# A change to a kernel

A Trainium2 kernel in raw Bass. Each change is traced through the code before it is run; then its result is given, and at the end why.

## The inputs

The reference program's inputs, by name, type and shape:

~~~text
x: float32 [8, 256, 128]
ctx_1024: float32 [8, 256, 128]
g_xattn: float32 [2]
g_ffn: float32 [2]
L0_xattn_Wq: float32 [128, 128]
L0_xattn_bq: float32 [128]
L0_xattn_Wk: float32 [128, 128]
L0_xattn_bk: float32 [128]
L0_xattn_Wv: float32 [128, 128]
L0_xattn_bv: float32 [128]
L0_xattn_Wo: float32 [128, 128]
L0_xattn_bo: float32 [128]
L0_ffn_integration_weight: float32 [128]
L0_ffn_mu: float32 [128]
L0_ffn_router_w1: float32 [128, 32]
L0_ffn_router_b1: float32 [32]
L0_ffn_router_w2: float32 [32, 8]
L0_ffn_router_b2: float32 [8]
L0_ffn_halt_w1: float32 [128, 32]
L0_ffn_halt_b1: float32 [32]
L0_ffn_halt_w2: float32 [32, 1]
L0_ffn_halt_b2: float32 [1]
L0_ffn_expert_w1: float32 [8, 256, 64]
L0_ffn_expert_b1: float32 [8, 64]
L0_ffn_expert_w2: float32 [8, 64, 384]
L0_ffn_expert_b2: float32 [8, 384]
L0_ffn_shared_w1: float32 [256, 64]
L0_ffn_shared_b1: float32 [64]
L0_ffn_shared_w2: float32 [64, 384]
L0_ffn_shared_b2: float32 [384]
L0_ffn_shared_weight: float32 []
L0_ffn_refine_w1: float32 [128, 256]
L0_ffn_refine_b1: float32 [256]
L0_ffn_refine_w2: float32 [256, 128]
L0_ffn_refine_b2: float32 [128]
L1_ffn_Wr: float32 [128, 8]
L1_ffn_br: float32 [8]
L1_ffn_W1: float32 [8, 128, 512]
L1_ffn_b1: float32 [8, 512]
L1_ffn_W2: float32 [8, 128, 512]
L1_ffn_b2: float32 [8, 512]
L1_ffn_W3: float32 [8, 512, 128]
L1_ffn_b3: float32 [8, 128]
~~~

## The kernel

This version passes the check below. Parts that the changes do not touch are left out, as marked.

~~~python
# ... lines 1 to 3 stand in the diff
F32 = mybir.dt.float32
F32R = mybir.dt.float32r
BF16 = mybir.dt.bfloat16
U32 = mybir.dt.uint32
U16 = mybir.dt.uint16
I32 = mybir.dt.int32
F8 = mybir.dt.float8e4
ALU = mybir.AluOpType
ACT = mybir.ActivationFunctionType
AX = mybir.AxisListType
B, S, D = 8, 256, 128
T = B * S
P = 128
NT = T // P
CH = 512
NC = T // CH
TC = CH // P
BC = CH // S
H, HD = 16, 8
PAIRS = H // 2
# ... lines 24 to 29 stand in the diff
EPS = 1e-5
E = 8
# ... lines 32 to 35 left out
ONE_BF16 = 0x3F80
# ... lines 37 to 39 left out
SLOTS = (E - 1) * REGION + BLOCKS * P
ROW = D + 2
WCOLS = 2 * FF + MT * D + 2 * MT
# ... lines 43 to 48 stand in the diff
        self.engine, self.semaphore, self.n = engine, semaphore, 0
    def then(self, instruction):
        instruction.then_inc(self.semaphore, 1)
        self.n += 1
    def wait(self):
        self.engine.wait_ge(self.semaphore, self.n)
def flamingo(nc, a, out):
    ctx = ExitStack()
    with ctx:
        def sb(name, shape, dt=F32):
            return ctx.enter_context(nc.sbuf_tensor(name, shape, dt))
        def sem(name):
            return ctx.enter_context(nc.semaphore(name))
        x = sb("x", [P, NT, D])
        xn = sb("xn", [P, NT, D])
        xT = sb("xT", [P, T])
        ident = sb("ident", [P, P])
        identb = sb("identb", [P, P], BF16)
        stats = sb("stats", [P, NT, 6])
        meanvar = sb("meanvar", [P, NT, 2])
        rstd = sb("rstd", [P, NT])
        minus_half = sb("minus_half", [P, NT])
# ... lines 71 to 78 stand in the diff
        ew2 = sb("ew2", [P, 4, 3 * D])
        eb2 = sb("eb2", [P, 3 * D])
        choice_rows = sb("choice_rows", [P, 6])
        eb2_parts = sb("eb2_parts", [P, 2, 3 * D], BF16)
        eb2_rows = sb("eb2_rows", [P, 2, 3 * D], BF16)
        sw1 = sb("sw1", [P, 2, 96])
        sb1 = sb("sb1", [96, 1])
# ... lines 86 to 90 left out
        shared_w = sb("shared_w", [P, 4])
        iota24 = sb("iota24", [P, 24])
        fw1 = sb("fw1", [P, 2 * D])
        fb1 = sb("fb1", [P, 2])
# ... lines 95 to 100 stand in the diff
        ctxT = sa("ctxT", [P, T])
# ... lines 102 to 125 left out
        def sm(name, shape, dt=F32):
            return stage_b.enter_context(nc.sbuf_tensor(name, shape, dt))
        hidden = sm("hidden", [P, 2, 4, NC, CH])
        hidden_end = nc.sbuf_base
        chosen = sm("chosen", [P, 2, 4, NC, CH], F8)
        shared_h = sm("shared_h", [96, NC, CH])
        soft = sm("soft", [P, 3, 2, CH])
        v = sm("v", [P, NC, CH])
        weight = sm("weight", [P, 2, NC, CH])
        sig_g = sm("sig_g", [P, 3, CH])
        sig_a = sm("sig_a", [P, 3, CH])
        halt = sm("halt", [P, CH])
        unmasked = sm("unmasked", [P, 2, CH])
# ... lines 139 to 156 stand in the diff
            return stage_c.enter_context(nc.sbuf_tensor(name, shape, dt))
        ctxT2 = sc("ctxT2", [P, T])
        ctxm = sc("ctxm", [P, NT, D])
# ... lines 160 to 169 left out
        before, ones = route_b[:, 0:P], route_b[:, P:2 * P]
# ... lines 171 to 212 left out
        psum = ctx.enter_context(nc.psum_tensor("psum", [P, 8, CH], F32))
        bank = [psum[:, i, :] for i in range(8)]
# ... lines 215 to 217 left out
        slots = [("max", 0, 0), ("max", 0, 1)]
# ... lines 219 to 232 left out
        xn_ready = sem("xn_ready")
        xT_psum = sem("xT_psum")
        xT_ready = sem("xT_ready")
# ... lines 236 to 243 left out
        v_aug_ready = sem("v_aug_ready")
        s1_ready = sem("s1_ready")
        max_done = sem("max_done")
# ... lines 247 to 249 left out
        exp_done = sem("exp_done")
# ... lines 251 to 253 left out
        x1_ready = sem("x1_ready")
        dve_step = sem("dve_step")
        pool_step = sem("pool_step")
        out_done = sem("out_done")
# ... lines 258 to 264 stand in the diff
        gap_ready = sem("gap_ready")
        exp_gap_ready = sem("exp_gap_ready")
# ... lines 267 to 273 stand in the diff
        weight_ready = sem("weight_ready")
        hidden_psum = sem("hidden_psum")
        gelu_done = sem("gelu_done")
        masked_first = sem("masked_first")
        masked_second = sem("masked_second")
# ... lines 279 to 284 left out
        state_ready = sem("state_ready")
# ... lines 286 to 330 left out
        back_in = [sem(f"back_in{c}") for c in range(NC)]
# ... lines 332 to 338 stand in the diff
            return slice(c * CH, (c + 1) * CH)
        ROUTE_AT = (5, 7)
# ... lines 341 to 346 stand in the diff
        def _(sp):
            xv = a["x"].rearrange("(t p) f -> p t f", p=P)
            sp.dma_start(x[:, 0:TC, :], xv[:, 0:TC, :]).then_inc(x_in[0], 16)
            for dst, src in ((ident, a["ident"]), (wqT, a["wqT"]), (wkT, a["wkT"]), (wvT, a["wvT"])):
                sp.dma_start(dst[:], src).then_inc(consts_in, 16)
            sp.dma_start(ctxT[:], a["ctxT"]).then_inc(ctx_in, 16)
            for c in range(1, NC):
                sp.dma_start(x[:, c * TC:(c + 1) * TC, :], xv[:, c * TC:(c + 1) * TC, :]).then_inc(x_in[c], 16)
            for dst, src in ((rw1, "rw1"), (rw2, "rw2"), (rb1, "rb1"), (ew1, "ew1"), (eb1, "eb1"), (ew2, "ew2"), (eb2, "eb2"),
                             (choice_rows, "choice_rows"), (sw1, "sw1"), (sb1, "sb1"), (sw2, "sw2"), (sb2, "sb2"), (hw2, "hw2"),
                             (mu, "mu"), (iota24, "iota24"), (fw1, "fw1"), (fb1, "fb1"), (fw2, "fw2")):
                sp.dma_start(dst[:], a[src]).then_inc(weights_in, 16)
# ... lines 359 to 364 stand in the diff
                sp.wait_ge(parts_ready, c + 1)
                pc = parts[:, c]
                for s, r0, r1, lo in ((0, 0, 3, 0), (0, 3, 4, 2), (0, 4, 6, 1)):
                    sp.dma_start(stacked[s, :, r0:r1, chunk(c)], pc[:, s, lo:lo + r1 - r0, :]).then_inc(stacked_out[c], 16)
                for r0, r1, part in ((0, 3, 2), (3, 5, 1), (5, 6, 0)):
                    sp.dma_start(stacked[1, :, r0:r1, chunk(c)],
                                 pc[:, 1, part:part + 1, :].to_broadcast([P, r1 - r0, CH])).then_inc(stacked_out[c], 16)
            def stack_in(c):
                sp.wait_ge(stacked_out[c], 96)
                for h in range(2):
                    rows = slice(64 * h, 64 * h + ROWS)
# ... lines 376 to 399 left out
            for b in range(3, B):
# ... lines 401 to 408 stand in the diff
            sp.dma_start(ctxT2[:], a["ctxT"]).then_inc(ctx2_in, 16)
            cv = a["ctx"].rearrange("(t p) f -> p t f", p=P)
            for c in range(NC):
                sp.dma_start(ctxm[:, c * TC:(c + 1) * TC, :], cv[:, c * TC:(c + 1) * TC, :]).then_inc(ctx2_in, 16)
# ... lines 413 to 454 left out
        def _(pool):
# ... lines 456 to 476 left out
            def add_output_bias():
                pool.wait_ge(bo_gated, 1)
                pool.wait_ge(parts_ready, NC)
                for c in range(NC):
                    pool.wait_ge(xn_ready, c + 1)
                    xc = x[:, c * TC:(c + 1) * TC, :]
# ... lines 483 to 488 stand in the diff
                    steps.wait()
                    for k in range(2):
                        rows = choice_rows[:, 3 * k + i:3 * k + i + 1]
# ... lines 492 to 505 left out
            for b in range(B):
# ... lines 507 to 510 left out
                for s in range(2):
                    dst = v_aug[:, b % BC].rearrange("p k (g a j) c -> p (k g) a j c", a=2, j=4)
                    src = v_all[:, 2 * b:2 * b + 2].rearrange("p t (g a j) d -> p (t g) a j d", a=2, j=4)
                    nc.gpsimd.tensor_copy(dst[:, :, s, :, 16 * s:16 * s + HD], src[:, :, s]).then_inc(v_aug_ready, 1)
# ... lines 515 to 517 left out
                if b > BC and b % BC == 0:
# ... lines 519 to 540 stand in the diff
                pool.wait_ge(weighed, c + 1)
                pool.wait_ge(second_rows, c + 1)
                pool.wait_ge(xn_ready, 3 * NC + c + 1)
# ... lines 544 to 562 left out
        def _(act):
# ... lines 564 to 568 left out
            for c in range(NC):
                act.wait_ge(xT_psum, c + 1)
                nc.scalar.copy(xT[:, chunk(c)], bank[4 * (c % 2)][:]).then_inc(xT_ready, 1)
                act.wait_ge(qkv_psum, c + 1)
                for s in range(2):
                    if c >= 1:
                        act.wait_ge(qk_used, 2 * (c - 1) + s + 1)
# ... lines 576 to 581 stand in the diff
                    if b:
                        act.wait_ge(max_rows_in[h], 64 * b)
                    nc.scalar.copy(maxT[:, h, :], s2[n % 2].bitcast(BF16)[0:16, 0:S]).then_inc(exp_done, 1)
                else:
                    g = GROUPS * b + h // 4
                    if h % 4 == 0 and g >= 2:
# ... lines 588 to 623 stand in the diff
            def softplus(it, c):
# ... lines 625 to 631 left out
            def sigmoids(it, c):
                n = NC * it + c
                if n:
                    act.wait_ge(state_ready, n)
# ... lines 636 to 638 left out
                for i, (dst, bias) in enumerate(outs):
                    w = gate_use(it, c) + i
# ... lines 641 to 648 stand in the diff
                    sigmoids(it, c)
            for c in range(NC):
                for m in range(2):
# ... lines 652 to 654 left out
                    nc.scalar.activation(w2t[:, m, :], bank[m][:], ACT.Gelu, bias=fb1[:, m:m + 1]).then_inc(refine_h_ready, 1)
# ... lines 656 to 708 left out
        def _(dve):
            steps = Chain(dve, dve_step)
            def layer_norm_stats(c):
                for t in range(c * TC, (c + 1) * TC):
                    steps.then(nc.vector.bn_stats(stats[:, t, :], x[:, t, :]))
                steps.wait()
                for t in range(c * TC, (c + 1) * TC):
                    last = nc.vector.bn_aggr(meanvar[:, t, :], stats[:, t, :])
                last.then_inc(stats_ready, 1)
            def layer_norm_apply(c, n):
                dve.wait_ge(rstd_ready, n)
                for t in range(c * TC, (c + 1) * TC):
                    last = nc.vector.tensor_scalar(xn[:, t, :], x[:, t, :], meanvar[:, t, 0:1], rstd[:, t:t + 1],
                                                   ALU.subtract, ALU.mult)
                last.then_inc(xn_ready, 1)
# ... lines 724 to 798 left out
            for b in range(B):
                for p in range(PAIRS):
# ... lines 801 to 804 left out
                    if b > 1 and b % BC == 1:
# ... lines 806 to 863 stand in the diff
                    dve.wait_ge(soft_psum, u + 1)
                    nc.vector.tensor_scalar(soft[:, k, c % 2, :], bank[2 + u % 3][:], sb2[:, 1:2] if k == 0 else 0.0, CAP,
                                            ALU.add, ALU.min).then_inc(capped_ready, 1)
# ... lines 867 to 877 left out
# ... lines 878 to 883 stand in the diff
            def first_step(c):
                s = [soft[:, k, c % 2, :] for k in range(3)]
                t = [w1t[:, k, :] for k in range(3)]
# ... lines 887 to 912 left out
            def second_step(c):
# ... lines 914 to 935 left out
# ... lines 936 to 943 stand in the diff
# ... lines 944 to 1089 left out
        def _(pe):
# ... lines 1091 to 1151 left out
            def keep_busy(dst, times, first=False):
                for _ in range(times):
                    nc.tensor.matmul(dst, identb[:], parts[:, 0, 0, 0, 0:S], start=first, stop=False, skip_group_check=True)
            def project(b):
                pe.wait_ge(attn_ready, b + 1)
                for q in range(2):
                    for half in range(2):
# ... lines 1159 to 1164 stand in the diff
# ... lines 1165 to 1171 left out
            for b in range(B):
                for h in range(H):
# ... lines 1174 to 1178 left out
                    if h in PAIR_AFTER:
                        n = PAIRS * b + LEAD + PAIR_AFTER.index(h)
                        if n < B * PAIRS:
                            if n % (BC * PAIRS) == 0:
                                pe.wait_ge(stacks_in[n // (BC * PAIRS)], 64)
                            if b and h in FILL:
                                if h == 0 and b >= 2:
                                    pe.wait_ge(x1_ready, b - 1)
                                keep_busy(o[b % 2][:, S:2 * S], FILL[h])
                            scores_by_query(n // PAIRS, n % PAIRS)
                    if b == B - 2 and 8 <= h <= 12:
# ... lines 1190 to 1265 stand in the diff
                    return nc.tensor.matmul(dst, sw2[:, cols], shared_h[:, c, :], start=True, stop=True)
                nc.tensor.matmul(dst, eb2_rows[:, k - 1, cols], routeT[:, c, :], start=True, stop=False)
# ... lines 1268 to 1270 left out
            def soft_parts(it, c):
# ... lines 1272 to 1274 left out
                pe.wait_ge(masked_second, 4 * n + 4)
# ... lines 1276 to 1279 left out
                    controller(bank[2 + u % 3][:], k, 1, c).then_inc(soft_psum, 1)
            def gate_parts(it, c):
                for i in range(7 if it else 4):
                    w = gate_use(it, c) + i
                    if w >= 3:
                        pe.wait_ge(sigmoid_done, w - 2)
                    dst = bank[5 + w % 3][:]
                    if i == 0:
                        last = nc.tensor.matmul(dst, hw2[:], shared_h[:, c, :], start=True, stop=True)
                    else:
# ... lines 1290 to 1297 stand in the diff
            pe.wait_ge(fb2_ready, 1)
            for c in range(NC):
                pe.wait_ge(state_ready, NC + c + 1)
# ... lines 1301 to 1313 left out
                last.then_inc(refined_psum, 1)
# ... lines 1315 to 1321 stand in the diff
            pe.wait_ge(refine_h_ready, 2 * NC)
            def rows_to_columns(c):
                pe.wait_ge(xn_ready, 3 * NC + c + 1)
                if c:
                    pe.wait_ge(xT_ready, 3 * NC + c)
# ... lines 1327 to 1339 left out
            def route_ranks(c):
# ... lines 1341 to 1344 left out
                at = RANK_AT + c * GR * E
# ... lines 1346 to 1447 left out
def lay_out(i, np):
    x = i["x"].reshape(T, D)
    context = i["ctx_1024"].reshape(T, D)
    wo = np.zeros((4, 2, 16, 2, D), np.float32)
    wo[:, :, :HD] = i["L0_xattn_Wo"].reshape(D, 2, 2, 4, HD).transpose(3, 2, 4, 1, 0)
# ... lines 1453 to 1459 stand in the diff
            choice_rows[32 * k + E * r:32 * k + E * r + E, 3 * k + r] = 1
# ... lines 1461 to 1467 stand in the diff
    sw2 = np.zeros((96, 3 * D), np.float32)
# ... lines 1469 to 1471 left out
    slots = np.zeros((SLOTS, ROW), np.float32)
# ... lines 1473 to 1478 left out
    route_b[:, P:] = ONE_BF16
    seen0 = np.ascontiguousarray(np.broadcast_to((REGION // P * e8).astype(np.float32).view(np.uint32) >> 16, (P, E))).astype(np.uint16)
# ... lines 1481 to 1487 stand in the diff
        "sw1": sw1, "sb1": np.concatenate([f["shared_b1"], f["halt_b1"]])[:, None], "sw2": sw2,
        "sb2": f["shared_b2"].reshape(3, P).T, "hw2": hw2, "hb2": f["halt_b2"], "mu": f["mu"][:, None],
        "shared_w": f["shared_weight"].reshape(1), "iota24": np.broadcast_to(np.tile(np.arange(E, dtype=np.float32), 3), (P, 24)),
# ... lines 1491 to 1525 left out
~~~

## The check

Each version is built for the chip and then run in the instruction-level simulator with its race detector on. The run must end, and the outputs must be finite and agree with the reference within bounds. A version can fail by a data race, a semaphore race, a deadlock, NaN or inf, wrong values, a read of memory that it has not written, or a refusal by the build. The simulator fills memory that was never written with NaN and refuses most reads of bytes that still belong to an earlier tile.

## Change 1, to the kernel above

~~~diff
--- before.py
+++ after.py
@@ -1,3 +1,4 @@
+import math
 from contextlib import ExitStack
 import concourse.bass as bass
 from concourse import mybir
@@ -24,6 +25,7 @@
 GROUPS = H // 4
 PAIR_AFTER = (0, 2, 4, 6, 8, 10, 12, 14)
 MAXIMA_AFTER = (1, 9)
+COPY_AFTER = (6, 7, 13)
 FILL = {0: 3, 2: 1, 4: 1, 6: 1, 8: 4, 10: 3, 12: 2}
 LEAD = PAIRS + 4
 ROWS = 6 * HD
@@ -43,6 +45,7 @@
 B1_AT, B2_AT, W3_AT = 2 * FF, 2 * FF + MT, 2 * FF + 2 * MT
 W_BUFS, X_BUFS = 4, 8
 AHEAD = 3
+L = NC - 1
 GR = 2 * TC
 class Chain:
     def __init__(self, engine, semaphore):
@@ -71,8 +74,8 @@
         gates = sb("gates", [P, 4])
         tg = sb("tg", [P, 4])
         rw1 = sb("rw1", [P, 32])
-        rw2 = sb("rw2", [32, E])
-        rb1 = sb("rb1", [32, 1])
+        rw2 = sb("rw2", [P, E])
+        rb1 = sb("rb1", [P, 1])
         rb2 = sb("rb2", [P, E])
         ew1 = sb("ew1", [P, 2, E * HID])
         eb1 = sb("eb1", [P, 4])
@@ -95,6 +98,9 @@
         fw2 = sb("fw2", [P, 2, D])
         iw = sb("iw", [P, D])
         fb2 = sb("fb2", [P, D])
+        choice_sel = sb("choice_sel", [P, 2, 4, P], BF16)
+        weight_sel = sb("weight_sel", [P, 2, P], BF16)
+        euler = sb("euler", [P, 8])
         stage_a = ctx.enter_context(ExitStack())
         def sa(name, shape, dt=F32):
             return stage_a.enter_context(nc.sbuf_tensor(name, shape, dt))
@@ -139,18 +145,15 @@
         routeT = sm("routeT", [P, NC, CH], BF16)
         w1t = sm("w1t", [P, 3, CH])
         w2t = sm("w2t", [P, 2, CH])
-        hf = hidden[:].rearrange("p k j c n -> p (k j c n)")
-        route = hf[:, 0:2048].rearrange("p (t n) -> p t n", n=P)
-        routeT32 = hf[:, 2048:4096].rearrange("p (c n) -> p c n", n=CH)
-        router_h = hf[0:32, 4096:6144].rearrange("p (c n) -> p c n", n=CH)
-        logits = hf[:, 6144:6272].rearrange("p (t n) -> p t n", n=E)
-        top = hf[:, 6272:6400].rearrange("p (t n) -> p t n", n=E)
-        top_at = hf[:, 6400:6528].rearrange("p (t n) -> p t n", n=E).bitcast(U32)
-        top_atf = hf[:, 6528:6560].rearrange("p (t n) -> p t n", n=2)
-        gap = hf[:, 6560:6576]
-        w_first = hf[:, 6576:6592]
-        choice_sel = hf[:, 6656:6656 + 512].bitcast(BF16).rearrange("p (k j n) -> p k j n", k=2, j=4)
-        weight_sel = hf[:, 7168:7168 + 256].rearrange("p (k n) -> p k n", k=2)
+        logits = sm("logits", [P, NT, E])
+        top = sm("top", [P, NT, E])
+        top_at = sm("top_at", [P, NT, E], U32)
+        top_atf = sm("top_atf", [P, NT, 2])
+        gap = sm("gap", [P, NT])
+        exp_gap = sm("exp_gap", [P, NT])
+        shares1 = sm("shares1", [P, NT, 2])
+        router_h = w1t[:, 0, :]
+        route = w1t[:, 1:3, :].rearrange("p a n -> p (a n)").bitcast(BF16).rearrange("p (t n) -> p t n", n=P)
         stage_b.close()
         stage_c = ExitStack()
         def sc(name, shape, dt=F32):
@@ -258,7 +261,7 @@
         weights_in = sem("weights_in")
         route_zero = sem("route_zero")
         eb2_ready = sem("eb2_ready")
-        selectors_in = sem("selectors_in")
+        logits_read = sem("logits_read")
         router_psum = sem("router_psum")
         router_h_ready = sem("router_h_ready")
         logits_psum = sem("logits_psum")
@@ -267,7 +270,7 @@
         route_ready = sem("route_ready")
         routeT_psum = sem("routeT_psum")
         routeT_ready = sem("routeT_ready")
-        routeT32_ready = sem("routeT32_ready")
+        chosen_odd_ready = sem("chosen_odd_ready")
         chosen_psum = sem("chosen_psum")
         chosen_ready = sem("chosen_ready")
         weight_psum = sem("weight_psum")
@@ -332,7 +335,7 @@
         added = sem("added")
         fb2_ready = sem("fb2_ready")
         N_CONSTS = 9
-        N_WEIGHTS = 23
+        N_WEIGHTS = 25
         N_SMALL2 = 8
         block = ctx.enter_context(nc.Block())
         def chunk(c):
@@ -341,6 +344,27 @@
         RANK_AT = NT * E
         TOTAL_AT = RANK_AT + NC * GR * E
         READS = tuple((step, c) for c in range(NC) for step in ("choose", "slots"))
+        routing = [("logits", 0, 0), ("logits", L, 0)]
+        for c in range(NC):
+            routing += [("routeT", c, 0)] + [("chosen", c, i) for i in range(8)] + [("weight", c, k) for k in range(2)]
+        def routing_bank(name, c, i=0):
+            return bank[5 + routing.index((name, c, i)) % 3]
+        def by_scalar(c, i):
+            return c == 0 or i % 2 == 0
+        def last_read(name, c, i=0):
+            n = routing.index((name, c, i))
+            if n < 3:
+                return ((exp_done, len(slots)), (x1_ready, B - 1), (x1_ready, B))[n]
+            was, d, j = routing[n - 3]
+            if was == "logits":
+                return logits_read, L if d == 0 else NC
+            if was == "routeT":
+                return routeT_ready, d + 1
+            if was == "weight":
+                return weight_ready, 2 * d + j + 1
+            if by_scalar(d, j):
+                return chosen_ready, j + 1 if d == 0 else 8 + 4 * (d - 1) + j // 2 + 1
+            return chosen_odd_ready, 4 * (d - 1) + j // 2 + 1
         def gate_use(it, c):
             return (4 + 3 * it) * c + 4 * NC * it
         @block.sync
@@ -359,6 +383,8 @@
             for dst, src in ((rb2, "rb2"), (hb2, "hb2"), (iw, "iw"), (fb2, "fb2")):
                 sp.dma_start(dst[:], a[src].partition_broadcast(P)).then_inc(weights_in, 16)
             sp.dma_start(shared_w[:, 0:1], a["shared_w"].partition_broadcast(P)).then_inc(weights_in, 16)
+            sp.dma_start(choice_sel[:].bitcast(U16), a["choice_sel"]).then_inc(weights_in, 16)
+            sp.dma_start(weight_sel[:].bitcast(U16), a["weight_sel"]).then_inc(weights_in, 16)
             for h in range(2):
                 sp.dma_start(ks[64 * h + ROWS:64 * h + ROWS + 2, :, :].bitcast(U16), a["key_ones"].rearrange("r (p n) -> r p n", p=PAIRS)).then_inc(key_ones, 16)
             def stack_out(c):
@@ -401,8 +427,6 @@
                 place_maxima(b, 0)
                 place_maxima(b, 1)
             sp.wait_ge(x1_ready, B)
-            sp.dma_start(choice_sel.bitcast(U16), a["choice_sel"]).then_inc(selectors_in, 16)
-            sp.dma_start(weight_sel, a["weight_sel"]).then_inc(selectors_in, 16)
             sp.dma_start(sorted_x.rearrange("(a b) f -> a (b f)", a=16 * (SLOTS // P)),
                          a["slots"].rearrange("(a b) f -> a (b f)", a=16 * (SLOTS // P))).then_inc(slots_cleared, 16)
             sp.wait_ge(gate_psum, gate_use(1, NC))
@@ -483,6 +507,11 @@
                     nc.gpsimd.tensor_tensor(xc, xc, bo[:].rearrange("p (o f) -> p o f", o=1).to_broadcast([P, TC, D]), ALU.add).then_inc(xb_ready, 1)
             def scale_weights():
                 pool.wait_ge(weights_in, 16 * N_WEIGHTS)
+                nc.gpsimd.memset(route, 0.0).then_inc(route_zero, 1)
+                steps.then(nc.gpsimd.memset(euler[:, 0:4], math.e))
+                steps.then(nc.gpsimd.memset(euler[:, 4:8], 1.0 / math.e))
+                steps.wait()
+                steps.then(nc.gpsimd.tensor_tensor(shared_w[:, 1:2], euler[:, 4:5], shared_w[:, 0:1], ALU.pow))
                 for i in range(3):
                     part = eb2_parts[:, 0, :]
                     steps.then(nc.gpsimd.tensor_copy(part, eb2[:]))
@@ -519,22 +548,29 @@
                     rstd_of_chunk(1, b // BC - 2)
             rstd_of_chunk(1, NC - 2)
             rstd_of_chunk(1, NC - 1)
-            pool.wait_ge(xn_ready, 2 * NC)
-            nc.gpsimd.memset(route, 0.0).then_inc(route_zero, 1)
+            for c in range(NC):
+                pool.wait_ge(gap_ready, c + 1)
+                tc = slice(c * TC, (c + 1) * TC)
+                nc.gpsimd.tensor_tensor(exp_gap[:, tc], euler[:, 0:TC], gap[:, tc], ALU.pow).then_inc(exp_gap_ready, 1)
+            for c in range(NC):
+                pool.wait_ge(chosen_ready, 8 + 4 * c)
+                pool.wait_ge(chosen_odd_ready, 4 * c)
+                for j in range(4):
+                    pool.wait_ge(masked_first, 4 * c + j + 1)
+                    h1 = hidden[:, 1, j, c, :]
+                    nc.gpsimd.tensor_tensor(h1, h1, chosen[:, 1, j, c, :], ALU.mult).then_inc(masked_second, 1)
             for c in range(NC):
                 pool.wait_ge(xn_ready, NC + c + 1)
                 pool.wait_ge(xT_psum, NC + c + 1)
                 pool.wait_ge(fb2_ready, 1)
                 xc = xn[:, c * TC:(c + 1) * TC, :]
                 steps.then(nc.gpsimd.tensor_tensor(xc, xc, fb2[:].rearrange("p (o f) -> p o f", o=1).to_broadcast([P, TC, D]), ALU.add))
-            pool.wait_ge(chosen_ready, 16)
-            for it in range(2):
-                for c in range(NC):
-                    n = it * NC + c
-                    for j in range(4):
-                        e = 4 * n + j
-                        pool.wait_ge(gelu_done, 5 * n + j + 1)
-                        nc.gpsimd.tensor_tensor(hidden[:, 1, j, c, :], unmasked[:, e % 2, :], chosen[:, 1, j, c, :], ALU.mult).then_inc(masked_second, 1)
+            for c in range(NC):
+                n = NC + c
+                for j in range(4):
+                    e = 4 * n + j
+                    pool.wait_ge(gelu_done, 5 * n + j + 1)
+                    nc.gpsimd.tensor_tensor(hidden[:, 1, j, c, :], unmasked[:, e % 2, :], chosen[:, 1, j, c, :], ALU.mult).then_inc(masked_second, 1)
             rstd_of(2)
             def send_rows(c, groups):
                 pool.wait_ge(slots_ready, c + 1)
@@ -576,6 +612,10 @@
                     ps = bank[4 * (c % 2) + 1 + s]
                     nc.scalar.activation(qk[:, s, :], ps[:], ACT.Identity, bias=qk_bias[:, s:s + 1]).then_inc(qk_high, 1)
                     nc.scalar.activation(parts[:, c, s, 2, :], ps[:], ACT.Identity, bias=qk_bias[:, s:s + 1]).then_inc(qk_high, 1)
+            def copy_columns(c):
+                act.wait_ge(xT_psum, NC + c + 1)
+                act.wait_ge(v_aug_ready, 4 * (c + 1))
+                nc.scalar.copy(xT[:, chunk(c)], bank[min(c, 2)][:]).then_inc(xT_ready, 1)
             for n, (what, b, h) in enumerate(slots):
                 act.wait_ge(s2_ready, n + 1)
                 if what == "max":
@@ -588,36 +628,55 @@
                         act.wait_ge(pv_done, g - 1)
                     nc.scalar.activation(probs[:, g % 2, h % 4, :, :], s2[n % 2].rearrange("p (k q) -> p k q", k=2), ACT.Exp,
                                          scale=float(HD) ** -0.5).then_inc(exp_done, 1)
+                    if b == B - 1 and h in COPY_AFTER:
+                        copy_columns(COPY_AFTER.index(h))
             act.wait_ge(weights_in, 16 * N_WEIGHTS)
-            for c in range(NC):
-                act.wait_ge(xT_psum, NC + c + 1)
-                nc.scalar.copy(xT[:, chunk(c)], bank[c][:]).then_inc(xT_ready, 1)
-            act.wait_ge(x1_ready, B)
-            for c in range(NC):
-                act.wait_ge(router_psum, c + 1)
-                nc.scalar.activation(router_h[:, c, :], bank[4 + c % 2][0:32, :], ACT.Gelu, bias=rb1[:, 0:1]).then_inc(router_h_ready, 1)
-            nc.scalar.activation(shared_w[:, 1:2], shared_w[:, 0:1], ACT.Exp, scale=-1.0)
-            act.wait_ge(gap_ready, 1)
-            nc.scalar.activation(w_first, gap, ACT.Exp).then_inc(exp_gap_ready, 1)
-            for c in range(NC):
-                act.wait_ge(routeT32_ready, c + 1)
-                nc.scalar.copy(routeT[:, c, :], routeT32[:, c, :]).then_inc(routeT_ready, 1)
-            for n in range(0, 8 * NC, 2):
-                k, j, c = n % 8 // 4, n % 4, n // 8
-                act.wait_ge(chosen_psum, n + 1)
-                nc.scalar.activation(chosen[:, k, j, c, :], bank[4 + n % 4][:], ACT.Copy, saturate=False).then_inc(chosen_ready, 1)
-            for n in range(2 * NC):
-                act.wait_ge(weight_psum, n + 1)
-                nc.scalar.copy(weight[:, n % 2, n // 2, :], bank[n % 4][:]).then_inc(weight_ready, 1)
             steps = Chain(act, act_step)
-            def gelus(it, c):
-                n = NC * it + c
+            def first_gelu(c, j):
+                m = 5 * c + j
+                act.wait_ge(hidden_psum, m + 1)
+                if j < 4:
+                    nc.scalar.activation(hidden[:, 1, j, c, :], bank[m % 2][:], ACT.Gelu, bias=eb1[:, j:j + 1]).then_inc(gelu_done, 1)
+                else:
+                    nc.scalar.activation(shared_h[:, c, :], bank[m % 2][0:96, :], ACT.Gelu, bias=sb1[:, 0:1]).then_inc(gelu_done, 1)
+            def router_gelu(rows, n):
+                act.wait_ge(router_psum, n)
+                nc.scalar.activation(router_h[rows, :], bank[3][rows, :], ACT.Gelu, bias=rb1[rows, 0:1]).then_inc(router_h_ready, 1)
+            def copy_route(c):
+                act.wait_ge(routeT_psum, c + 1)
+                nc.scalar.copy(routeT[:, c, :], routing_bank("routeT", c).bitcast(BF16)[:, 0:CH]).then_inc(routeT_ready, 1)
+            def keep_choice(c, i):
+                act.wait_ge(chosen_psum, 8 * c + i + 1)
+                nc.scalar.activation(chosen[:, i // 4, i % 4, c, :], routing_bank("chosen", c, i), ACT.Copy, saturate=False).then_inc(chosen_ready, 1)
+            def keep_weights(c):
+                for k in range(2):
+                    act.wait_ge(weight_psum, 2 * c + k + 1)
+                    nc.scalar.copy(weight[:, k, c, :], routing_bank("weight", c, k)).then_inc(weight_ready, 1)
+            router_gelu(slice(0, 32 * L), L)
+            for j in range(5):
+                first_gelu(0, j)
+            first_gelu(1, 0)
+            first_gelu(1, 1)
+            copy_columns(L)
+            first_gelu(1, 2)
+            router_gelu(slice(32 * L, P), NC)
+            first_gelu(1, 3)
+            first_gelu(1, 4)
+            for c in range(NC):
+                copy_route(c)
+                for i in range(8):
+                    if by_scalar(c, i):
+                        keep_choice(c, i)
+                    if c + 2 < NC and i < 5:
+                        first_gelu(c + 2, i)
+                keep_weights(c)
+            def gelus(c):
+                n = NC + c
                 for j in range(4):
                     e = 4 * n + j
                     act.wait_ge(hidden_psum, 5 * n + j + 1)
-                    if e >= 2:
-                        act.wait_ge(masked_first, e - 1)
-                        act.wait_ge(masked_second, e - 1)
+                    act.wait_ge(masked_first, e - 1)
+                    act.wait_ge(masked_second, e - 1)
                     nc.scalar.activation(unmasked[:, e % 2, :], bank[(5 * n + j) % 2][:], ACT.Gelu, bias=eb1[:, j:j + 1]).then_inc(gelu_done, 1)
                 act.wait_ge(hidden_psum, 5 * n + 5)
                 nc.scalar.activation(shared_h[:, c, :], bank[(5 * n + 4) % 2][0:96, :], ACT.Gelu, bias=sb1[:, 0:1]).then_inc(gelu_done, 1)
@@ -641,8 +700,9 @@
                     act.wait_ge(gate_psum, w + 1)
                     nc.scalar.activation(dst[:] if i == 0 else dst, bank[5 + w % 3][:], ACT.Sigmoid, bias=bias).then_inc(sigmoid_done, 1)
             for it in range(2):
-                for c in range(NC):
-                    gelus(it, c)
+                if it:
+                    for c in range(NC):
+                        gelus(c)
                 for c in range(NC):
                     nc.scalar.preload_act_table_set("natural_log_exp_and_others")
                     softplus(it, c)
@@ -806,58 +866,89 @@
                         if p == 3:
                             dve.wait_ge(x1_ready, b - 1)
                             layer_norm_stats(b // BC - 1)
-                        if p == 6:
+                        if p == (4 if b == B - 1 else 6):
                             layer_norm_apply(b // BC - 1, NC + b // BC)
                     maxima_of(PAIRS * b + LEAD + p)
             normalise(B - 1)
             residual(B - 1)
+            def choose_experts(c):
+                tc = slice(c * TC, (c + 1) * TC)
+                dve.wait_ge(logits_psum, 1 if c < L else 2)
+                nc.vector.tensor_tensor(logits[:, tc, :],
+                                        routing_bank("logits", 0 if c < L else L)[:, c * TC * E:(c + 1) * TC * E].rearrange("p (t e) -> p t e", e=E),
+                                        rb2[:].rearrange("p (o e) -> p o e", o=1).to_broadcast([P, TC, E]), ALU.add).then_inc(logits_read, 1)
+                dve.wait_ge(logits_read, c + 1)
+                for t in range(c * TC, (c + 1) * TC):
+                    steps.then(nc.vector.max(top[:, t, :], logits[:, t, :]))
+                steps.wait()
+                nc.vector.tensor_tensor(gap[:, tc], top[:, tc, 1], top[:, tc, 0], ALU.subtract).then_inc(gap_ready, 1)
+                for t in range(c * TC, (c + 1) * TC):
+                    steps.then(nc.vector.max_index(top_at[:, t, :], top[:, t, :], logits[:, t, :]))
+                steps.wait()
+                steps.then(nc.vector.tensor_copy(top_atf[:, tc, :], top_at[:, tc, 0:2]))
+                steps.wait()
+                for k in range(2):
+                    steps.then(nc.vector.tensor_tensor(route[:, tc, 32 * k:32 * k + 24],
+                                                       iota24[:].rearrange("p (o e) -> p o e", o=1).to_broadcast([P, TC, 24]),
+                                                       top_atf[:, tc, k:k + 1].to_broadcast([P, TC, 24]), ALU.is_equal))
+            def weigh_choices(c):
+                tc = slice(c * TC, (c + 1) * TC)
+                sh = shares1[:, tc, :]
+                dve.wait_ge(exp_gap_ready, c + 1)
+                steps.then(nc.vector.tensor_scalar(gap[:, tc], exp_gap[:, tc], 1.0, None, ALU.add))
+                steps.wait()
+                steps.then(nc.vector.reciprocal(gap[:, tc], gap[:, tc]))
+                steps.wait()
+                steps.then(nc.vector.tensor_scalar(sh[:, :, 0], gap[:, tc], shared_w[:, 3:4], None, ALU.mult))
+                steps.wait()
+                steps.then(nc.vector.tensor_tensor(sh[:, :, 1], sh[:, :, 0], exp_gap[:, tc], ALU.mult))
+                steps.wait()
+                for r in range(3):
+                    part = route[:, tc, 64 + r:P:32]
+                    last = nc.vector.tensor_copy(part, sh)
+                    if r == 2:
+                        last.then_inc(route_ready, 1)
+                        break
+                    steps.then(last)
+                    steps.wait()
+                    steps.then(nc.vector.tensor_tensor(sh, sh, part, ALU.subtract))
+                    steps.wait()
             dve.wait_ge(x1_ready, B)
-            layer_norm_stats(NC - 1)
-            layer_norm_apply(NC - 1, 2 * NC)
-            dve.wait_ge(logits_psum, 1)
+            layer_norm_stats(L)
             dve.wait_ge(weights_in, 16 * N_WEIGHTS)
-            steps.then(nc.vector.tensor_tensor(logits, bank[6][:, 0:NT * E].rearrange("p (t e) -> p t e", e=E),
-                                               rb2[:].rearrange("p (o e) -> p o e", o=1).to_broadcast([P, NT, E]), ALU.add))
-            steps.wait()
-            for t in range(NT):
-                steps.then(nc.vector.max(top[:, t, :], logits[:, t, :]))
-            steps.wait()
-            for t in range(NT):
-                steps.then(nc.vector.max_index(top_at[:, t, :], top[:, t, :], logits[:, t, :]))
-            nc.vector.tensor_tensor(gap, top[:, :, 1], top[:, :, 0], ALU.subtract).then_inc(gap_ready, 1)
-            steps.wait()
-            steps.then(nc.vector.tensor_copy(top_atf, top_at[:, :, 0:2]))
-            steps.wait()
+            dve.wait_ge(eb2_ready, 1)
             dve.wait_ge(route_zero, 1)
-            for k in range(2):
-                nc.vector.tensor_tensor(route[:, :, 32 * k:32 * k + 24], iota24[:].rearrange("p (o e) -> p o e", o=1).to_broadcast([P, NT, 24]),
-                                        top_atf[:, :, k:k + 1].to_broadcast([P, NT, 24]), ALU.is_equal)
-            dve.wait_ge(exp_gap_ready, 1)
             steps.then(nc.vector.tensor_scalar(shared_w[:, 2:3], shared_w[:, 1:2], 1.0, None, ALU.add))
-            steps.then(nc.vector.tensor_scalar(gap, w_first, 1.0, None, ALU.add))
             steps.wait()
             steps.then(nc.vector.reciprocal(shared_w[:, 2:3], shared_w[:, 2:3]))
-            steps.then(nc.vector.reciprocal(gap, gap))
             steps.wait()
             steps.then(nc.vector.tensor_tensor(shared_w[:, 3:4], shared_w[:, 2:3], shared_w[:, 1:2], ALU.mult))
-            steps.wait()
-            steps.then(nc.vector.tensor_scalar(route[:, :, 64], gap, shared_w[:, 3:4], None, ALU.mult))
-            steps.wait()
-            nc.vector.tensor_tensor(route[:, :, 96], route[:, :, 64], w_first, ALU.mult).then_inc(route_ready, 1)
-            for c in range(NC):
-                dve.wait_ge(routeT_psum, c + 1)
-                nc.vector.tensor_copy(routeT32[:, c, :], bank[c][:]).then_inc(routeT32_ready, 1)
-            for n in range(1, 8 * NC, 2):
-                k, j, c = n % 8 // 4, n % 4, n // 8
-                dve.wait_ge(chosen_psum, n + 1)
-                nc.vector.tensor_copy(chosen[:, k, j, c, :], bank[4 + n % 4][:], saturate=False).then_inc(routeT32_ready, 1)
-            dve.wait_ge(chosen_ready, 4 * NC)
-            dve.wait_ge(weight_psum, 2 * NC)
+            choose_experts(0)
+            layer_norm_apply(L, 2 * NC)
+            choose_experts(1)
+            weigh_choices(0)
+            choose_experts(2)
+            weigh_choices(1)
+            choose_experts(L)
+            weigh_choices(2)
+            weigh_choices(L)
             def mask_first(it, c):
+                if not it:
+                    dve.wait_ge(chosen_ready, 8 + 4 * c)
+                    dve.wait_ge(chosen_odd_ready, 4 * c)
                 for j in range(4):
                     e = 4 * (NC * it + c) + j
                     dve.wait_ge(gelu_done, 5 * (NC * it + c) + j + 1)
-                    nc.vector.tensor_tensor(hidden[:, 0, j, c, :], unmasked[:, e % 2, :], chosen[:, 0, j, c, :], ALU.mult).then_inc(masked_first, 1)
+                    src = unmasked[:, e % 2, :] if it else hidden[:, 1, j, c, :]
+                    nc.vector.tensor_tensor(hidden[:, 0, j, c, :], src, chosen[:, 0, j, c, :], ALU.mult).then_inc(masked_first, 1)
+            def keep_odd_choices(c):
+                for i in range(1, 8, 2):
+                    dve.wait_ge(chosen_psum, 8 * c + i + 1)
+                    nc.vector.tensor_copy(chosen[:, i // 4, i % 4, c, :], routing_bank("chosen", c, i), saturate=False).then_inc(chosen_odd_ready, 1)
+            mask_first(0, 0)
+            for c in range(1, NC):
+                keep_odd_choices(c)
+                mask_first(0, c)
             def softplus(it, c):
                 def capped(k):
                     u = 3 * (NC * it + c) + k
@@ -878,6 +969,7 @@
             def scale_first(c):
                 s = [soft[:, k, c % 2, :] for k in range(3)]
                 dve.wait_ge(soft_done, 3 * c + 3)
+                dve.wait_ge(weight_ready, 2 * c + 2)
                 steps.then(nc.vector.tensor_scalar(s[0], s[0], shared_w[:, 2:3], None, ALU.mult))
                 steps.then(nc.vector.tensor_tensor(s[1], s[1], weight[:, 0, c, :], ALU.mult))
                 steps.then(nc.vector.tensor_tensor(s[2], s[2], weight[:, 1, c, :], ALU.mult))
@@ -936,8 +1028,9 @@
                 steps.wait()
                 nc.vector.tensor_tensor(xc, xc, t[0], ALU.add).then_inc(state_ready, 1)
             for it in range(2):
-                for c in range(NC):
-                    mask_first(it, c)
+                if it:
+                    for c in range(NC):
+                        mask_first(it, c)
                 for c in range(NC):
                     softplus(it, c)
                     (scale_second if it else scale_first)(c)
@@ -1159,6 +1252,16 @@
                         last = nc.tensor.matmul(o[b % 2][:, q * D:(q + 1) * D], attnT[:, b % 2, half, q * P:(q + 1) * P], wo[:, half, :],
                                                 start=(half == 0), stop=(half == 1))
                 last.then_inc(y_psum, 1)
+            def transpose_chunk(c, norm, at):
+                pe.wait_ge(xn_ready, NC * norm + c + 1)
+                for t in range(TC):
+                    last = nc.tensor.transpose(bank[at][:, t * P:(t + 1) * P], xn[:, c * TC + t, :], ident[:])
+                last.then_inc(xT_psum, 1)
+            def router(c):
+                if c == 0:
+                    pe.wait_ge(weights_in, 16 * N_WEIGHTS)
+                pe.wait_ge(xT_ready, NC + c + 1)
+                nc.tensor.matmul(bank[3][32 * c:32 * c + 32, :], rw1[:], xT[:, chunk(c)], start=True, stop=True).then_inc(router_psum, 1)
             pe.wait_ge(qk_high, 4 * NC)
             pe.wait_ge(v_ready, NC)
             pe.wait_ge(stacks_in[0], 64)
@@ -1190,76 +1293,95 @@
                         keep_busy(o[b % 2][:, S:2 * S], 1)
                     if b == B - 1:
                         if h == 0:
+                            pe.wait_ge(x1_ready, b - 1)
                             pe.wait_ge(max_done, PAIRS * B)
-                        keep_busy(bank[0][:, 0:S], 1, True)
+                        if h <= 12:
+                            keep_busy(o[b % 2][:, S:2 * S], 1)
+                        if h == 4:
+                            transpose_chunk(0, 1, 0)
+                            transpose_chunk(1, 1, 1)
+                        if h == 10:
+                            router(0)
+                            router(1)
+                        if h == 12:
+                            transpose_chunk(2, 1, 2)
+                        if h == 15:
+                            router(2)
                     if h % 4 == 1 and h > 4:
                         weigh_values(b, h // 4 - 1)
                     if h == 8 and b > 0:
                         project(b - 1)
             weigh_values(B - 1, GROUPS - 1)
-            def transpose_chunk(c, norm, first):
-                pe.wait_ge(xn_ready, NC * norm + c + 1)
+            def hidden_unit(it, c, j):
+                m = 5 * (NC * it + c) + j
+                if m == 0:
+                    pe.wait_ge(xT_ready, NC + 2)
+                if m >= 2:
+                    pe.wait_ge(gelu_done, m - 1)
+                if j < 4:
+                    w, dst = ew1[:, :, j * P:(j + 1) * P], bank[m % 2][:]
+                else:
+                    w, dst = sw1, bank[m % 2][0:96, :]
+                last = nc.tensor.matmul(dst, w[:, 0, :], xT[:, chunk(c)], start=True, stop=not it)
+                if it:
+                    last = nc.tensor.matmul(dst, w[:, 1, :], v[:, c, :], start=False, stop=True)
+                last.then_inc(hidden_psum, 1)
+            def router_logits(first, chunks):
+                pe.wait_ge(*last_read("logits", first))
+                dst = routing_bank("logits", first)
+                for c in chunks:
+                    for t in range(TC):
+                        n = c * TC + t
+                        last = nc.tensor.matmul(dst[:, n * E:(n + 1) * E], router_h[32 * c:32 * c + 32, t * P:(t + 1) * P],
+                                                rw2[32 * c:32 * c + 32, :], start=True, stop=True)
+                last.then_inc(logits_psum, 1)
+            def transpose_route(c):
+                pe.wait_ge(route_ready, c + 1)
+                pe.wait_ge(*last_read("routeT", c))
+                dst = routing_bank("routeT", c).bitcast(BF16)
                 for t in range(TC):
-                    last = nc.tensor.transpose(bank[first + c][:, t * P:(t + 1) * P], xn[:, c * TC + t, :], ident[:])
-                last.then_inc(xT_psum, 1)
-            pe.wait_ge(max_done, PAIRS * B)
-            for c in range(NC - 1):
-                transpose_chunk(c, 1, 0)
+                    last = nc.tensor.transpose(dst[:, t * P:(t + 1) * P], route[:, c * TC + t, :], identb[:])
+                last.then_inc(routeT_psum, 1)
+            def spread_choice(c, i):
+                pe.wait_ge(*last_read("chosen", c, i))
+                nc.tensor.matmul(routing_bank("chosen", c, i), choice_sel[:, i // 4, i % 4, :], routeT[:, c, :],
+                                 start=True, stop=True).then_inc(chosen_psum, 1)
+            def spread_weights(c):
+                for k in range(2):
+                    pe.wait_ge(*last_read("weight", c, k))
+                    nc.tensor.matmul(routing_bank("weight", c, k), weight_sel[:, k, :], routeT[:, c, :],
+                                     start=True, stop=True).then_inc(weight_psum, 1)
+            for j in range(3):
+                hidden_unit(0, 0, j)
             project(B - 1)
-            pe.wait_ge(weights_in, 16 * N_WEIGHTS)
-            pe.wait_ge(x1_ready, B)
-            transpose_chunk(NC - 1, 1, 0)
-            for c in range(NC):
-                pe.wait_ge(xT_ready, NC + c + 1)
-                if c >= 2:
-                    pe.wait_ge(router_h_ready, c - 1)
-                nc.tensor.matmul(bank[4 + c % 2][0:32, :], rw1[:], xT[:, chunk(c)], start=True, stop=True).then_inc(router_psum, 1)
-            for c in range(NC):
-                pe.wait_ge(router_h_ready, c + 1)
-                for t in range(TC):
-                    n = c * TC + t
-                    last = nc.tensor.matmul(bank[6][:, n * E:(n + 1) * E], router_h[:, c, t * P:(t + 1) * P], rw2[:], start=True, stop=True)
-            last.then_inc(logits_psum, 1)
-            pe.wait_ge(route_ready, 1)
-            pe.wait_ge(selectors_in, 32)
-            for c in range(NC):
-                for t in range(TC):
-                    last = nc.tensor.transpose(bank[c][:, t * P:(t + 1) * P], route[:, c * TC + t, :], ident[:])
-                last.then_inc(routeT_psum, 1)
-            for n in range(8 * NC):
-                k, j, c = n % 8 // 4, n % 4, n // 8
+            pe.wait_ge(router_h_ready, 1)
+            router_logits(0, range(L))
+            hidden_unit(0, 0, 3)
+            hidden_unit(0, 0, 4)
+            hidden_unit(0, 1, 0)
+            hidden_unit(0, 1, 1)
+            pe.wait_ge(xT_ready, NC + L)
+            transpose_chunk(L, 1, 2)
+            hidden_unit(0, 1, 2)
+            router(L)
+            hidden_unit(0, 1, 3)
+            pe.wait_ge(router_h_ready, 2)
+            router_logits(L, (L,))
+            hidden_unit(0, 1, 4)
+            for c in range(NC):
+                transpose_route(c)
                 pe.wait_ge(routeT_ready, c + 1)
-                if n >= 4 and n % 2 == 0:
-                    pe.wait_ge(chosen_ready, n // 2 - 1)
-                if n >= 4 and n % 2 == 1:
-                    pe.wait_ge(routeT32_ready, NC + n // 2 - 1)
-                nc.tensor.matmul(bank[4 + n % 4][:], choice_sel[:, k, j, :], routeT[:, c, :], start=True, stop=True).then_inc(chosen_psum, 1)
-            pe.wait_ge(routeT_ready, NC)
-            pe.wait_ge(routeT32_ready, NC)
-            for n in range(2 * NC):
-                if n >= 4:
-                    pe.wait_ge(weight_ready, n - 3)
-                nc.tensor.matmul(bank[n % 4][:], weight_sel[:, n % 2, :], routeT32[:, n // 2, :], start=True, stop=True).then_inc(weight_psum, 1)
+                for i in range(8):
+                    spread_choice(c, i)
+                    if c + 2 < NC and i < 5:
+                        hidden_unit(0, c + 2, i)
+                spread_weights(c)
             pe.wait_ge(weight_ready, 2 * NC)
-            pe.wait_ge(chosen_ready, 4 * NC)
-            pe.wait_ge(routeT32_ready, NC + 4 * NC)
             pe.wait_ge(eb2_ready, 1)
             def hidden_units(it, c):
-                n = NC * it + c
-                if it:
-                    pe.wait_ge(state_ready, c + 1)
+                pe.wait_ge(state_ready, c + 1)
                 for j in range(5):
-                    m = 5 * n + j
-                    if m >= 2:
-                        pe.wait_ge(gelu_done, m - 1)
-                    if j < 4:
-                        w, dst = ew1[:, :, j * P:(j + 1) * P], bank[m % 2][:]
-                    else:
-                        w, dst = sw1, bank[m % 2][0:96, :]
-                    last = nc.tensor.matmul(dst, w[:, 0, :], xT[:, chunk(c)], start=True, stop=not it)
-                    if it:
-                        last = nc.tensor.matmul(dst, w[:, 1, :], v[:, c, :], start=False, stop=True)
-                    last.then_inc(hidden_psum, 1)
+                    hidden_unit(it, c, j)
             def controller(dst, k, part, c):
                 cols = slice(part * D, (part + 1) * D)
                 if k == 0:
@@ -1290,8 +1412,9 @@
                         last = controller(dst, (i - 1) % 3, 2 if i < 4 else 0, c)
                     last.then_inc(gate_psum, 1)
             for it in range(2):
-                for c in range(NC):
-                    hidden_units(it, c)
+                if it:
+                    for c in range(NC):
+                        hidden_units(it, c)
                 for c in range(NC):
                     soft_parts(it, c)
                     gate_parts(it, c)
@@ -1315,7 +1438,7 @@
             pe.wait_ge(soft_done, 6 * NC)
             pe.wait_ge(sigmoid_done, gate_use(1, NC))
             for c in range(NC):
-                transpose_chunk(c, 2, 4)
+                transpose_chunk(c, 2, 4 + c)
             pe.wait_ge(xT_ready, 3 * NC)
             pe.wait_ge(ctx2_in, 16 * (NC + 1))
             pe.wait_ge(x2_ready, NC)
@@ -1453,7 +1576,7 @@
     f = {k[len("L0_ffn_"):]: v for k, v in i.items() if k.startswith("L0_ffn_")}
     choice_rows = np.zeros((P, 6), np.float32)
     choice_sel = np.zeros((P, 2, 4, P), np.uint16)
-    weight_sel = np.zeros((P, 2, P), np.float32)
+    weight_sel = np.zeros((P, 2, P), np.uint16)
     eb2 = np.zeros((P, 3 * D), np.float32)
     for k in range(2):
         for r in range(3):
@@ -1461,7 +1584,7 @@
             eb2[32 * k + E * r:32 * k + E * r + E] = f["expert_b2"]
         for e in range(E):
             choice_sel[32 * k + e, k, e // 2, HID * (e % 2):HID * (e % 2) + HID] = ONE_BF16
-        weight_sel[64 + 32 * k, k] = 1
+        weight_sel[64 + 32 * k:67 + 32 * k, k] = ONE_BF16
     sw1 = np.zeros((P, 2, 96), np.float32)
     sw1[:, :, :HID] = f["shared_w1"].reshape(2, P, HID).transpose(1, 0, 2)
     sw1[:, 0, HID:] = f["halt_w1"]
@@ -1481,7 +1604,7 @@
     home = (np.arange(2, dtype=np.uint32)[None, None, :] * T + np.arange(NT, dtype=np.uint32)[None, :, None] * P
             + np.arange(P, dtype=np.uint32)[:, None, None]).reshape(P, 2 * NT, 1)
     return {
-        "rw1": f["router_w1"], "rw2": f["router_w2"], "rb1": f["router_b1"][:, None], "rb2": f["router_b2"],
+        "rw1": f["router_w1"], "rw2": np.tile(f["router_w2"], (4, 1)), "rb1": np.tile(f["router_b1"], 4)[:, None], "rb2": f["router_b2"],
         "ew1": f["expert_w1"].transpose(1, 0, 2).reshape(2, P, E * HID).transpose(1, 0, 2),
         "eb1": f["expert_b1"].reshape(4, P).T, "ew2": f["expert_w2"].reshape(4, P, 3 * D).transpose(1, 0, 2),
         "eb2": eb2, "choice_rows": choice_rows, "choice_sel": choice_sel, "weight_sel": weight_sel,
~~~

### Trace

1. The diff, hunk by hunk.
- Header: `import math`, `COPY_AFTER = (6, 7, 13)`, `L = 3`.
- `rw2` and `rb1` grow to 128 partitions. `choice_sel`, `weight_sel` (now bf16) and `euler` become permanent.
- The views over `hidden` become own tensors. `router_h` is `w1t[:, 0]`, and `route` is bf16 over `w1t[:, 1:3]`.
- Semaphores: `logits_read` and `chosen_odd_ready` replace `selectors_in` and `routeT32_ready`. `N_WEIGHTS` becomes 25.
- New table `routing` with `routing_bank` (banks 5 to 7), `by_scalar` and `last_read`.
- SP loads the selectors with the weights.
- Pool: early memset of `route`, exponentials by `ALU.pow`, in-place masking of `hidden[:, 1]` for the first iteration.
- ACT: `copy_columns` inside the last batch, then `first_gelu`, `router_gelu`, `copy_route`, `keep_choice`, `keep_weights`.
- DVE: per-chunk `choose_experts` and `weigh_choices`, then `keep_odd_choices` and `mask_first`.
- PE: transposes and router in the last batch, hidden units woven into routing, old waits before the iterations removed.
- `lay_out`: tiled `rw2` and `rb1`, three rows per weight selector.

2. Weight count. The tuple holds 18 loads, then 4 broadcasts, `shared_w` and 2 selectors: 18+4+1+2 = 25. This equals `N_WEIGHTS`.

3. Space. Permanent tensors come to about 50 KB, with the five omitted lines taken as `sw2`, `sb2`, `hw2`, `hb2` and `mu`. Stage B is 65536+16384+8192+12288+8192+16384+12288+2048+4096+4096+6144+4096 = 159744, plus 1920 of small tensors, or 161664. The sum is near 211.5 KB against about 212,800 usable. It appears to fit. The omitted declarations prevent an exact total.

4. Last-batch transposes. `pe.wait_ge(max_done, PAIRS * B)` at h=0 precedes the writes of banks 0, 1 and 2. ACT copies chunk 0 after h=6 and chunk 1 after h=7, while PE transposed both at h=4. `router(0)` at h=10 needs `xT_ready` 5 and `router(1)` needs 6, both produced by then. Chunk 2 is transposed at h=12, copied after h=13 and used at h=15. No cycle forms there.

5. Hidden units. m=0 waits `xT_ready` 6, so banks 0 and 1 have been copied out. m=2 waits `gelu_done` 1. Chunk 3 reuses bank 2 after `xT_ready` 7. ACT reaches `copy_columns(L)` after m=6, which PE issued before the transpose. `router(L)` writes partitions 96 to 127 of bank 3, a quadrant the first `router_gelu` does not read. This order runs.

6. Logits. Chunks 0, 1 and 2 use stationary rows starting at 0, 32 and 64, and all write bank 5 with 8 columns per matmul and no wait between them. Is that legal? The Trainium skill's PSUM page says different row tiles may not write one bank at the same time, and that matmuls of four or more columns raised the collision. PE issue order alone does not close this. Whether the simulator models it is not shown, so it remains a second hazard.

7. DVE routing. `logits_read` is waited at c+1 before `max`. `gap_ready` follows the `top` wait. Pool's `exp_gap_ready` precedes the overwrite of `gap`. `part` is written, awaited, subtracted and awaited again, and the third copy carries `route_ready`. Columns 64+r and 96+r match `weight_sel` rows 64..66 and 96..98. `shared_w[:, 1:2]` is covered by `eb2_ready`, which comes after Pool's `steps.wait()` calls. The values look right.

8. `route` aliasing `w1t`. DVE writes `w1t` only in the controller step, after `soft_psum`. PE issues that after `weight_ready` 8, hence after all route transposes. Closed. The stage A overlap of the early memset depends on omitted lines.

9. `last_read` by hand. n=3 is chosen(0,0) in bank 5 and waits `logits_read` 3. n=4, bank 6, waits `logits_read` 4. n=5, bank 7, waits `routeT_ready` 1. n=6 waits `chosen_ready` 1. Chunk 1 starts at n=13: routeT at 13, chosen at 14 to 21. chosen(1,3), n=17, follows chosen(1,0), whose count is 8+0+0+1 = 9. All are right inside the table.

10. The end of the table. Chunk 3 starts at 2+33 = 35: routeT 35, chosen 36 to 43, weights 44 and 45. chosen(3,7) is n=43, bank 5+43%3 = 6. It is odd with c=3, so DVE reads it: `nc.vector.tensor_copy(chosen[...], routing_bank("chosen", c, i), ...).then_inc(chosen_odd_ready, 1)`, bringing that semaphore to 12. Weight 0 (n=44, bank 7) waits for n=41, count 4*2+2+1 = 11. Weight 1 (n=45, bank 5) waits for n=42, an ACT read. Nothing in the table waits for `chosen_odd_ready` 12.

11. Who writes bank 6 next? The old code had `pe.wait_ge(routeT32_ready, NC + 4 * NC)` and `pe.wait_ge(chosen_ready, 4 * NC)` before the iterations. Both are gone. `pe.wait_ge(weight_ready, 2 * NC)` and `pe.wait_ge(eb2_ready, 1)` remain. `weight_ready` comes from ACT, which in chunk 3 waits only for `routeT_psum`, its even choices and `weight_psum`. It therefore says nothing about DVE's last odd read.

12. `gate_parts(0, 0)`: `gate_use(0, 0)` = 0, so w is 0..3, and `if w >= 3` leaves w=0,1,2 without a wait. w=1 has `dst = bank[5 + w % 3][:]` = bank 6 and is written by `controller`. Does `soft_parts(0, 0)` cover it? Its printed wait is `masked_second` 4, which is chunk 0 only. DVE did `mask_first(0, 0)` before `keep_odd_choices(1)`, so that value can stand well before `keep_odd_choices(3)` ends. `controller` prints no wait, and the omitted lines of `soft_parts` cannot be read. A wait there of the same per-chunk form, such as `masked_first` 4, would also be satisfied by chunk 0. The first three soft writes go to banks 2 to 4, whose DVE reads come later.

13. Thus PE's write of bank 6 at w=1 and DVE's read of chosen(3,7) from bank 6 have no ordering path: same bank, same 128 partitions. PE would usually arrive later, since soft parts and w=0 come first. That is timing and not order. No cycle was found in the new queue order.

14. Weighing. The bank 6 write against an unawaited VectorE read is a missing dependency left by the removed odd-copy wait, and it exists on every schedule. The row tiles sharing bank 5 point to the same class of failure. The forecast is a data race on PSUM, with less likelihood of a pass through an unseen wait.

Verdict before the run: it fails with a data race (chance of passing: 23 in 100).

### Result

The version failed with a data race.

~~~text
PsumBankConflict: PSUM bank conflict (core 0): PE WRITE(psum) and the earlier PE WRITE(psum) both use PSUM bank 5, partitions 0-31, and nothing orders them: the earlier instruction is PE instruction #1017 and engine PE is only synchronized with PE instructions through #1007. PSUM collision: two Tensor Engine matmuls from different row tiles (stationary operands at SBUF partitions 0 and 32, tiling mode 32x128) write the same PSUM bank quadrant (partitions 0-127 and 0-127) without ordering. The PE array runs different row tiles of one tiling mode concurrently; on trn2 this is NRT error 1004 (PSUM_COLLISION) at 4 or more fp32 columns per matmul and silently wrong sums at 1-2 columns.
Prior Instruction I-6761 :  PE Matmult out=[dt.float32@psum_set+2584:[[4096, 128], [1, 8]]] in=[dt.float32@rw2_set:[[8, 32], [1, 8]], dt.float32@w1t_set+384:[[1536, 32], [1, 128]]] start_tensor_calc=True stop_tensor_calc=True tile_size=(32, 128) tile_position=(0, 0) 
Current Instruction I-6762 :  PE Matmult out=[dt.float32@psum_set+2592:[[4096, 128], [1, 8]]] in=[dt.float32@rw2_set+256:[[8, 32], [1, 8]], dt.float32@w1t_set+49152:[[1536, 32], [1, 128]]] start_tensor_calc=True stop_tensor_calc=True tile_size=(32, 128) tile_position=(32, 0) 
  Fil
~~~

## Trying a fix

Step 6 found it: I-6761 and I-6762 are `router_logits` matmuls of chunks 0 and 1, row tiles 0 and 32, both into bank 5. This repair puts completion waits between chunks and a reader wait past all three. Steps 10 to 13's missing `chosen_odd_ready` 12 is mended too.

~~~diff
--- before.py
+++ after.py
@@ -874,5 +874,5 @@
             def choose_experts(c):
                 tc = slice(c * TC, (c + 1) * TC)
-                dve.wait_ge(logits_psum, 1 if c < L else 2)
+                dve.wait_ge(logits_psum, L if c < L else NC)
                 nc.vector.tensor_tensor(logits[:, tc, :],
                                         routing_bank("logits", 0 if c < L else L)[:, c * TC * E:(c + 1) * TC * E].rearrange("p (t e) -> p t e", e=E),
@@ -1331,9 +1331,11 @@
                 dst = routing_bank("logits", first)
                 for c in chunks:
+                    if c > first:
+                        pe.wait_ge(logits_psum, c)
                     for t in range(TC):
                         n = c * TC + t
                         last = nc.tensor.matmul(dst[:, n * E:(n + 1) * E], router_h[32 * c:32 * c + 32, t * P:(t + 1) * P],
                                                 rw2[32 * c:32 * c + 32, :], start=True, stop=True)
-                last.then_inc(logits_psum, 1)
+                    last.then_inc(logits_psum, 1)
             def transpose_route(c):
                 pe.wait_ge(route_ready, c + 1)
@@ -1378,4 +1380,5 @@
                 spread_weights(c)
             pe.wait_ge(weight_ready, 2 * NC)
+            pe.wait_ge(chosen_odd_ready, 4 * L)
             pe.wait_ge(eb2_ready, 1)
             def hidden_units(it, c):
~~~

Chunks 1 and 2 now wait for counts 1 and 2, so no two row tiles meet in bank 5. DVE waits for 3 there and for 4 in bank 6, so it never reads bank 5 during a write. The wait for 12 odd copies needs only work PE has already issued, so no cycle forms. The remaining risk is the early `route` memset over stage A memory and other left-out lines, which the first message may have hidden. Chance of passing: 77 in 100.

The patched version passed the check.

The run confirms that waits on `logits_psum` between chunks cure the row-tile fault; the version was not run on a chip. It gives up the overlap of the three row tiles. A bank per chunk would keep it. The wait for `chosen_odd_ready` 12 holds PE until DVE has masked chunks 0 to 2. Whether it was missing rests on left-out lines, and no run tested it alone.

## Why change 1 failed

Queue order on TensorE is enough within one row tile but not between different row tiles of one tiling mode that write the same bank and quadrant. The rule is in the message and in the Trainium skill's PSUM page. Before the change, `router_h = hf[0:32, ...]` kept every chunk on the same rows, so one bank served a single row tile. A chip would be harmed: each matmul writes 8 fp32 columns, and that page measured error 1004 at four or more.

The trace in hindsight. The forecast before the run was right, but its leading cause was not the reported one. Step 6 had the real pair and left it as "a second hazard".

Step 14 is false in its ranking: it puts the "bank 6 write against an unawaited VectorE read" first. PE issues the logits matmuls before any `gate_parts` write, and on every schedule nothing beyond queue order separates those of chunks 0, 1 and 2.

The bank 6 fault of steps 10 to 13 rests partly on left-out lines of `soft_parts` and `controller`. The patched version adds a wait there, but no run had that wait missing with the first fault cured, so nothing shown settles whether the fault was real. Step 3's total is a guess over left-out declarations; the run shows that the build fits. The first result settles step 6's doubt: the simulator does model row tiles. The early memset of `route`, which step 8 left open, raised no fault in the patched version.

To carry over. When a change spreads a stationary operand over partitions 0, 32, 64 and 96, check that no two matmuls from different row tiles of one tiling mode write the same PSUM bank and 32-partition quadrant without a wait for completion or an explicit drain between them. TensorE issue order does not suffice.
